# A change to a kernel

A Trainium2 kernel in Tile for eight cores. Each change is traced through the code before it is run; then its result is given, and at the end why.

## The inputs

From the reference program:

~~~python
kernel_name = 'mk_adj_resnorm_d1_adj_r2_ab6410'
_drawn_inputs = setup_float32
def setup_float32(seed: int=0):
    np.random.seed(seed)
    _w = jnp.asarray
    def _rec_inputs():
        import jax
        import jax.numpy as jnp
        _gk = jax.random.key(0)
        x = 7.22e-05 + 1 * jax.random.normal(jax.random.fold_in(_gk, 1), (8, 2048, 128), jnp.float32)
        _a = jax.random.bernoulli(jax.random.fold_in(_gk, 2), 0.0078125, (2048, 2048))
        _a = jnp.logical_or(_a, jnp.swapaxes(_a, -1, -2))
        _a = jnp.logical_or(_a, jnp.eye(2048, dtype=bool))
        _af = _a.astype(jnp.float32)
        _af = _af * jax.random.uniform(jax.random.fold_in(_gk, 3), (2048, 2048), jnp.float32, 0.05, 0.119748)
        adj = _af
        return (x, adj)
    x, adj = _rec_inputs()
    def _L0_gnn_setup():
        import jax, jax.numpy as jnp
        import numpy as np
        B, N, F_IN, F_OUT = (8, 2048, 128, 128)
        key = jax.random.key(0)
        k1, k2, k3 = jax.random.split(key, 3)
        H = jax.random.normal(k1, (B, N, F_IN), dtype=jnp.float32)
        W = jax.random.normal(k2, (F_IN, F_OUT), dtype=jnp.float32) * (1.0 / np.sqrt(F_IN))
        A = jax.random.normal(k3, (N, N), dtype=jnp.float32) * (1.414 * np.sqrt(2.0 / (N + N)))
        return {'H': H, 'W': W, 'A': A}
    _L0_gnn_all = _L0_gnn_setup()
    _L0_gnn_in = {k: v for k, v in _L0_gnn_all.items() if k in ('W',)}
    del _L0_gnn_all
    return {'x': x, 'adj': adj, 'L0_gnn_W': _L0_gnn_in['W']}
def setup_float32(seed=0):
    import zlib
    import numpy as np
    out = dict(_drawn_inputs(seed))
    spreads = {}
    factors = {}
    for name, (base, spread) in spreads.items():
        noise = np.random.default_rng([zlib.crc32(name.encode()), seed]).standard_normal(out[name].shape)
        drawn = base * np.exp(spread * noise) if base else spread * noise
        out[name] = jnp.asarray(drawn.astype(out[name].dtype))
    for name, factor in factors.items():
        out[name] = (out[name] * factor).astype(out[name].dtype)
    return out
def setup_inputs():
    return {k: jnp.asarray(v).astype(jnp.bfloat16) for k, v in setup_float32(0).items()}
~~~

## The kernel

This version passes the check below.

~~~python
import concourse.bass as bass
from concourse import mybir
from concourse.libnrt import PhysicalAddress
from concourse.masks import make_identity
from concourse.replica_groups import get_dma_mask_from_physical, logical_to_physical_core_id
BF = mybir.dt.bfloat16
F32 = mybir.dt.float32
ALU = mybir.AluOpType
ACTF = mybir.ActivationFunctionType
AXX = mybir.AxisListType.X
ENG = mybir.EngineType
XORDER = [0, 1, 2, 3, 7, 4, 5, 6]
ORDERED = {ENG.PE, ENG.Activation, ENG.DVE, ENG.Pool}
B, N, F = 8, 2048, 128
R = 8
ROWS = N // R
EPS = 1e-5
TINY = 1.5e-35
def input_shard_spec():
    return {}
def kernel(tc, ins, outs):
    nc = tc.nc
    x, adj, w = ins["x"], ins["adj"], ins["L0_gnn_W"]
    out = outs[0]
    pid_v = nc.vector.partition_id()
    with (
        tc.sbuf_pool(name="const", bufs=1) as const,
        tc.sbuf_pool(name="work", bufs=3) as work,
        tc.sbuf_pool(name="xpool", bufs=4) as xpool,
        tc.psum_pool(name="psum", bufs=5) as psum,
        tc.psum_pool(name="psumz", bufs=2) as psumz,
        tc.psum_pool(name="psum1", bufs=1) as psum1,
    ):
        with tc.manual_schedule(engines=ORDERED):
            arow = [None] + [const.tile([128, 2, 256], BF, name=f"arow{d}") for d in range(1, 5)]
            acol = [const.tile([128, 2, 256], BF, name=f"acol{d}") for d in range(5)]
            srx = {d: const.tile([128, 2, 256], BF, name=f"srx{d}") for d in range(5, 8)}
            xb = {b: xpool.tile([128, 8, 256], BF, name="xb") for b in XORDER[:4]}
            w_sb = const.tile([128, 128], BF, name="w_sb")
            mine = const.tile([128, 4, 2], F32, name="mine")
            def x_pieces(b, k):
                cuts = {0, 8, 8 - k if k else 4}
                if b == 0:
                    cuts |= {4, 2} if k == 4 else {4, 6} if k == 0 else {4}
                cuts = sorted(cuts)
                return [(lo, hi, (k + lo) % 8) for lo, hi in zip(cuts[:-1], cuts[1:])]
            def x_load(b, k, lo, hi, j):
                xv = x[b].rearrange("(j p t) f -> p j (t f)", t=2, p=128)
                nc.sync.dma_start(out=xb[b][:, lo:hi, :], in_=xv[:, j : j + hi - lo, :])
            ident = const.tile([128, 128], BF, name="ident")
            make_identity(nc, ident[:])
            for arm in tc.SwitchCoreId([ENG.SP, ENG.Pool], n=128):
                k = arm.logical % 8
                own = slice(k * ROWS, (k + 1) * ROWS)
                def load_row(d):
                    j = (k + d) % 8
                    nc.sync.dma_start(
                        out=arow[d][:],
                        in_=adj[own, j * ROWS : (j + 1) * ROWS].rearrange("(h q) m -> q h m", h=2),
                    )
                def load_col(d, eng):
                    j = (k + d) % 8
                    eng.dma_start(
                        out=acol[d][:],
                        in_=adj[j * ROWS : (j + 1) * ROWS, own].rearrange("(p t) n -> p t n", t=2),
                    )
                for d in (2, 3, 4):
                    load_col(d, nc.gpsimd)
                load_col(0, nc.sync)
                load_row(1)
                load_col(1, nc.sync)
                for d in (2, 3, 4):
                    load_row(d)
                x_load(0, k, *x_pieces(0, k)[0])
            yall = [const.tile([128, R, 2, 128], BF, name=f"yall{b}") for b in range(B)]
            dext = const.tile([128, 18, 4, 2], F32, name="dext")
            with tc.collective(
                replica_groups=[list(range(8))], shared_outs=[dext[:]] + [t[:] for t in srx.values()] + [t[:] for t in yall],
                sems=5 + B
            ) as cc:
                dsem, *ysem = cc.sems
                rsem = {d: ysem.pop() for d in (5, 6, 7)}
                wz = const.tile([128, 512], BF, name="wz")
                nc.vector.memset(wz[:], 0.0)
                ones = const.tile([128, 1], BF, name="ones")
                nc.vector.memset(ones[:], 1.0)
                warm = const.tile([128, 1], F32, name="warm")
                nc.vector.memset(warm[:], 1.0)
                nc.scalar.activation(warm[:], warm[:], ACTF.Sqrt)
                dyn = const.tile([128, 8], F32, name="dyn")
                nc.vector.memset(dyn[:, bass.ds(pid_v, 1)], 1.0)
                zwarm = psumz.tile([128, 512], F32, name="z")
                for _ in range(5):
                    nc.tensor.matmul(zwarm[:], lhsT=wz[:, 0:128], rhs=wz[:], start=True, stop=True)
                sraw = [const.tile([128, 2, 256], BF, name=f"sraw{d}") for d in range(5)]
                dps = psum1.tile([128, 2], F32, name="dps")
                def s_tile(dst, d, t, first=True):
                    for s in range(2):
                        if d == 0:
                            blk, o = acol[0][:, s, :], dst.rearrange("p (q s) -> p s q", s=2)[:, s, :]
                        else:
                            blk, o = arow[d][:, s, :], dst[:, s * 128 : (s + 1) * 128]
                        nc.tensor.matmul(
                            o,
                            lhsT=blk.rearrange("q (p t) -> q t p", t=2)[:, t, :],
                            rhs=ident[:],
                            start=(first and s == 0),
                            stop=False,
                            skip_group_check=True,
                        )
                    nc.tensor.matmul(
                        dst,
                        lhsT=ident[:],
                        rhs=acol[d][:, t, :],
                        start=False,
                        stop=True,
                        skip_group_check=True,
                    )
                def relu(d, t, sps):
                    part = mine[:, 3 - d, t : t + 1] if 1 <= d <= 3 else None
                    if t == 0:
                        nc.scalar.activation(sraw[d][:, t, :], sps, ACTF.Relu, accum_out=part)
                    elif part is None:
                        nc.vector.tensor_scalar(sraw[d][:, t, :], sps, 0.0, None, op0=ALU.max)
                    else:
                        nc.vector.tensor_scalar(sraw[d][:, t, :], sps, 0.0, 0.0, op0=ALU.max, op1=ALU.add, accum_out=part)
                def row_sums(d, t):
                    for s in range(2):
                        nc.tensor.matmul(
                            dps[:, s : s + 1],
                            lhsT=sraw[d][:, t, :].rearrange("p (q s) -> p s q", s=2)[:, s, :],
                            rhs=ones[:],
                            start=(d == 0 and t == 0 and s == 0),
                            stop=(d == 4 and t == 1),
                            skip_group_check=True,
                        )
                def send_blocks():
                    for arm in tc.SwitchCoreId([ENG.Pool], n=128):
                        rank = arm.logical % 8
                        base = arm.logical - rank
                        phys = [logical_to_physical_core_id(base + r, arm.node_id_4) for r in range(8)]
                        for e in (1, 2, 3):
                            to = phys[(rank + e) % 8]
                            dst = PhysicalAddress.from_phys(to, node_id=arm.node_id_4)
                            cc.remote_dma(
                                srx[8 - e][:].rearrange("p t n -> p (t n)"),
                                sraw[e][:].rearrange("p t n -> p (t n)"),
                                remote_sem=rsem[8 - e],
                                pid=dst.pnc,
                                routing_id=dst.rid,
                                dma_engine_mask=get_dma_mask_from_physical(phys[rank], to),
                            )
                todo = []
                for d, t in [(d, t) for d in range(5) for t in range(2)]:
                    sps = psum.tile([128, 512], F32, name="ps")
                    s_tile(sps[:, 0:256], d, t)
                    relu(d, t, sps[:, 0:256])
                    todo.append((d, t))
                    if (d, t) == (3, 1):
                        send_blocks()
                    if len(todo) > 3:
                        row_sums(*todo.pop(0))
                nc.vector.tensor_copy(w_sb[:, 0:2], sraw[4][:, 1, 0:2])
                while todo:
                    row_sums(*todo.pop(0))
                nc.vector.tensor_scalar(mine[:, 3, :], dps[:], TINY, None, op0=ALU.max)
                inc = cc.remote_dma_broadcast_einops(
                    dext[:, 3:11].rearrange("p r e s -> p r (e s)"),
                    mine[:].rearrange("p e s -> p (e s)"),
                    remote_sem=dsem,
                    repeat="R p f -> S p R f",
                )
                for arm in tc.SwitchCoreId([ENG.SP], n=128):
                    k = arm.logical % 8
                    nc.sync.dma_start(out=w_sb[:], in_=w[:, :])
                    for b in XORDER[:4]:
                        for piece in x_pieces(b, k)[(1 if b == 0 else 0) :]:
                            x_load(b, k, *piece)
                late = {}
                for arm in tc.SwitchCoreId([ENG.Pool], n=128):
                    rank = arm.logical % 8
                    base = arm.logical - rank
                    phys = [logical_to_physical_core_id(base + r, arm.node_id_4) for r in range(8)]
                    for e in (1, 2, 3):
                        mask = get_dma_mask_from_physical(phys[(rank - e) % 8], phys[rank])
                        cc.wait_inc(rsem[8 - e], bin(mask).count("1"), acquire=[srx[8 - e][:]])
                spair = [psum.tile([128, 512], F32, name="ps") for _ in range(3)]
                for d in (7, 6, 5):
                    for t in range(2):
                        late[d, t] = spair[d - 5][:, t * 256 : (t + 1) * 256]
                        for s in range(2):
                            nc.tensor.matmul(
                                late[d, t].rearrange("p (q s) -> p s q", s=2)[:, s, :],
                                lhsT=srx[d][:, s, :].rearrange("q (p t) -> q t p", t=2)[:, t, :],
                                rhs=ident[:],
                                start=(t == 0 and s == 0),
                                stop=(t == 1 and s == 1),
                                skip_group_check=True,
                            )
                cc.wait_inc(dsem, inc, acquire=[dext[:]])
                nc.scalar.copy(dext[:, 0:3], dext[:, 8:11])
                nc.vector.tensor_copy(dext[:, 11:18], dext[:, 3:10])
                drot = const.tile([128, 8, 2], F32, name="drot")
                win = dext[:].rearrange("p i e s -> p (i e s)")[:, bass.ds(pid_v * 8, 88)]
                gath = bass.AP(
                    win.tensor,
                    win.offset,
                    [list(win.ap[0]), [8, 8], [1, 2], [10, 4]],
                    runtime_checks=win.runtime_checks,
                )
                nc.vector.tensor_reduce(drot[:], gath, axis=AXX, op=ALU.add)
                crot = const.tile([128, 16], F32, name="crot")
                dsq = const.tile([128, 16], F32, name="dsq")
                nc.scalar.activation(dsq[:], drot[:].rearrange("p d s -> p (d s)"), ACTF.Sqrt)
                nc.vector.reciprocal(crot[:], dsq[:])
                sp = [const.tile([128, 2, 256], BF, name=f"sp{d}") for d in range(8)]
                dinv = const.tile([128, 2], F32, name="dinv")
                ndinv = const.tile([128, 2], F32, name="ndinv")
                dsafe = const.tile([128, 2], F32, name="dsafe")
                epsd = const.tile([128, 2], F32, name="epsd")
                wneg = const.tile([128, 128], BF, name="wneg")
                ORDER = [(d % 8, t) for d in range(1, 9) for t in range(2)]
                on_act = {(2, 0), (3, 1), (4, 1), (5, 0), (6, 0), (7, 0)}
                for d, t in ORDER:
                    c = crot[:, 2 * d + t : 2 * d + t + 1]
                    if d >= 5:
                        if (d, t) in on_act:
                            nc.scalar.activation(sp[d][:, t, :], late[d, t], ACTF.Copy, scale=c)
                        else:
                            nc.vector.tensor_scalar(sp[d][:, t, :], late[d, t], c, None, op0=ALU.mult)
                    elif d == 0:
                        nc.gpsimd.tensor_scalar(sp[d][:, t, :], sraw[d][:, t, :], c, None, op0=ALU.mult)
                    elif (d, t) in on_act:
                        nc.scalar.activation(sp[d][:, t, :], sraw[d][:, t, :], ACTF.Copy, scale=c)
                    else:
                        nc.vector.tensor_scalar(sp[d][:, t, :], sraw[d][:, t, :], c, None, op0=ALU.mult)
                    if (d, t) == (4, 0):
                        nc.vector.scalar_tensor_tensor(
                            dsafe[:], drot[:, 0, :], TINY, drot[:, 0, :], op0=ALU.is_le, op1=ALU.add
                        )
                    if (d, t) == (4, 1):
                        nc.scalar.activation(dinv[:], dsafe[:], ACTF.Sqrt)
                    if (d, t) == (6, 1):
                        nc.vector.tensor_scalar(ndinv[:], dinv[:], -1.0, None, op0=ALU.mult)
                    if d == 0:
                        dg = sp[0][:, t, :].rearrange("p (q s) -> p s q", s=2)[:, t, :]
                        nc.vector.scalar_tensor_tensor(dg, ident[:], ndinv[:, t : t + 1], dg, op0=ALU.mult, op1=ALU.add)
                nc.vector.tensor_scalar(epsd[:], dsafe[:], EPS, None, op0=ALU.mult)
                nc.scalar.mul(wneg[:], w_sb[:], -1.0)
                def main(zs, b, rhs, order):
                    for d, t in order:
                        nc.tensor.matmul(
                            zs,
                            lhsT=xb[b][:, d, t * 128 : (t + 1) * 128],
                            rhs=rhs(sp[d][:, t, :]),
                            start=((d, t) == ORDER[0]),
                            stop=((d, t) == ORDER[-1]),
                        )
                def scaled_x(b):
                    xd = (const if b == B - 1 else work).tile([128, 2, 128], F32, name="xd7" if b == B - 1 else "xd")
                    for s in range(2):
                        nc.scalar.activation(
                            xd[:, s, :], xb[b][:, 0, s * 128 : (s + 1) * 128], ACTF.Copy, scale=dinv[:, s : s + 1]
                        )
                    return xd
                def finish(b, z, zt, lo, hi, act_norm):
                    pr = slice(lo, hi)
                    nc.scalar.copy(zt[:, 2 * lo : 2 * hi], z[:, 0 : 2 * (hi - lo)])
                    yield
                    ops = psum.tile([128, 512], F32, name="ps")
                    for s in range(2):
                        nc.tensor.matmul(
                            ops[0:hi, s * 128 : (s + 1) * 128],
                            lhsT=zt[:].rearrange("f (q s) -> f s q", s=2)[:, s, 0:hi],
                            rhs=wneg[:],
                            start=(s == 0),
                            stop=True,
                            skip_group_check=True,
                        )
                    h = work.tile([128, 2, 128], BF, name="h")
                    st = work.tile([128, 2, 6], F32, name="st")
                    mv = work.tile([128, 2, 2], F32, name="mv")
                    rstd = work.tile([128, 2], F32, name="rstd")
                    nc.vector.scalar_tensor_tensor(
                        h[pr].rearrange("p s o -> p (s o)"),
                        ops[pr, 0:256],
                        0.0,
                        xds[b][pr].rearrange("p s o -> p (s o)"),
                        op0=ALU.max,
                        op1=ALU.add,
                    )
                    for s in range(2):
                        nc.vector.bn_stats(st[pr, s, :], h[pr, s, :])
                    for s in range(2):
                        nc.vector.bn_aggr(mv[pr, s, :], st[pr, s, :])
                    yield
                    for s in range(2):
                        nc.scalar.activation(
                            rstd[pr, s : s + 1], mv[pr, s, 1:2], ACTF.Sqrt, bias=epsd[pr, s : s + 1]
                        )
                    nc.vector.reciprocal(rstd[pr], rstd[pr])
                    if act_norm:
                        nmr = work.tile([128, 2], F32, name="nmr")
                        nc.vector.scalar_tensor_tensor(
                            nmr[pr], mv[pr, :, 0], -1.0, rstd[pr], op0=ALU.mult, op1=ALU.mult
                        )
                    for s in range(2):
                        if act_norm:
                            nc.scalar.activation(
                                yall[b][pr, 0, s, :],
                                h[pr, s, :],
                                ACTF.Identity,
                                scale=rstd[pr, s : s + 1],
                                bias=nmr[pr, s : s + 1],
                            )
                        else:
                            nc.vector.tensor_scalar(
                                yall[b][pr, 0, s, :],
                                h[pr, s, :],
                                mv[pr, s, 0:1],
                                rstd[pr, s : s + 1],
                                op0=ALU.subtract,
                                op1=ALU.mult,
                            )
                    yield
                units = [(b, 0, 128) for b in XORDER[:4]] + [(B - 1, 0, 64)]
                units += [(b, 0, 128) for b in XORDER[5:]] + [(B - 1, 64, 128)]
                zt7 = const.tile([128, 256], BF, name="zt7")
                xds = {units[0][0]: scaled_x(units[0][0])}
                pend = None
                for i, (b, lo, hi) in enumerate(units):
                    z = psumz.tile([128, 512], F32, name="z")
                    zs = z[:, 0 : 2 * (hi - lo)]
                    rhs = lambda v: v[:, 2 * lo : 2 * hi]
                    early = 5 if hi - lo == 128 else 8
                    main(zs, b, rhs, ORDER[:early])
                    if pend is not None:
                        next(pend)
                        if hi - lo == 128:
                            next(pend)
                    main(zs, b, rhs, ORDER[early:])
                    zt = work.tile([128, 256], BF, name="zt") if hi - lo == 128 else zt7
                    cur = finish(b, z, zt, lo, hi, False)
                    next(cur)
                    if i + 4 < 8:
                        nb = XORDER[i + 4]
                        xb[nb] = xpool.tile([128, 8, 256], BF, name="xb")
                        for arm in tc.SwitchCoreId([ENG.SP], n=128):
                            for piece in x_pieces(nb, arm.logical % 8):
                                x_load(nb, arm.logical % 8, *piece)
                    if i + 1 < len(units) and units[i + 1][0] not in xds:
                        xds[units[i + 1][0]] = scaled_x(units[i + 1][0])
                    if i == len(units) - 1:
                        next(cur)
                        next(pend)
                        next(cur)
                    elif hi - lo < 128:
                        next(pend)
                    pend = cur
                outv = out.rearrange("b (r q s) o -> b q r (s o)", r=R, s=2)
                for arm in tc.SwitchCoreId([ENG.Pool, ENG.SP], n=128):
                    rank = arm.logical % 8
                    base = arm.logical - rank
                    phys = [logical_to_physical_core_id(base + k, arm.node_id_4) for k in range(8)]
                    if rank == 0:
                        cc.wait_entry_barrier(synchronizes=[])
                        total = sum(bin(get_dma_mask_from_physical(phys[k], phys[0])).count("1") for k in range(1, 8))
                        for (b, lo, hi), sem in zip(units, ysem):
                            cc.wait_inc(sem, total, acquire=[yall[b][lo:hi]])
                            nc.sync.dma_start(
                                out=outv[b][lo:hi], in_=yall[b][lo:hi].rearrange("q r s o -> q r (s o)")
                            )
                    else:
                        root = PhysicalAddress.from_phys(phys[0], node_id=arm.node_id_4)
                        for (b, lo, hi), sem in zip(units, ysem):
                            cc.remote_dma(
                                yall[b][lo:hi, rank].rearrange("q s o -> q (s o)"),
                                yall[b][lo:hi, 0].rearrange("q s o -> q (s o)"),
                                remote_sem=sem,
                                pid=root.pnc,
                                routing_id=root.rid,
                                dma_engine_mask=get_dma_mask_from_physical(phys[rank], phys[0]),
                            )
~~~

## The check

Each version is built for the chip and then run in the instruction-level simulator with its race detector on. The run must end, and the outputs must be finite and agree with the reference within bounds. A version can fail by a data race, a semaphore race, a deadlock, NaN or inf, wrong values, a read of memory that it has not written, or a refusal by the build. The simulator fills memory that was never written with NaN and refuses most reads of bytes that still belong to an earlier tile. Tile gives a tile its slot at its first write; tiles of one tag take their slots in the order in which the code first writes them, while other ready work may be reordered; a deadlock over slots is found when the kernel is built.

## Change 1, to the kernel above

~~~diff
--- before.py
+++ after.py
@@ -76,10 +76,11 @@
             dext = const.tile([128, 18, 4, 2], F32, name="dext")
             with tc.collective(
                 replica_groups=[list(range(8))], shared_outs=[dext[:]] + [t[:] for t in srx.values()] + [t[:] for t in yall],
-                sems=5 + B
+                sems=6 + B
             ) as cc:
                 dsem, *ysem = cc.sems
                 rsem = {d: ysem.pop() for d in (5, 6, 7)}
+                lsem = ysem.pop()
                 wz = const.tile([128, 512], BF, name="wz")
                 nc.vector.memset(wz[:], 0.0)
                 ones = const.tile([128, 1], BF, name="ones")
@@ -146,6 +147,7 @@
                                 srx[8 - e][:].rearrange("p t n -> p (t n)"),
                                 sraw[e][:].rearrange("p t n -> p (t n)"),
                                 remote_sem=rsem[8 - e],
+                                local_sem=lsem,
                                 pid=dst.pnc,
                                 routing_id=dst.rid,
                                 dma_engine_mask=get_dma_mask_from_physical(phys[rank], to),
~~~

### Trace

1. Hunk 1: `sems=5 + B` becomes `sems=6 + B`, and `lsem = ysem.pop()` is added after the `rsem` line. It touches the semaphore list that `dsem`, `rsem`, `lsem` and `ysem` share. Hunk 2: `local_sem=lsem` is added to `cc.remote_dma` in `send_blocks`, which sends `sraw[1..3]` to `srx[7..5]` on peers. No tile, PSUM bank, pool tag, shape or index changes.

2. Does the pop steal a semaphore from an output unit? Before, 13 semaphores gave one `dsem` and 12 in `ysem`. Three pops left 9. After, 14 give `dsem` and 13, three pops leave 10, and `lsem` leaves 9. `units` holds 4 from `XORDER[:4]`, 1 for `(7, 0, 64)`, 3 from `XORDER[5:]` and 1 for `(7, 64, 128)`, so 9. Every unit in `zip(units, ysem)` has its own semaphore. With indices 0 to 13, `dsem` is 0, `rsem[5]` 13, `rsem[6]` 12, `rsem[7]` 11, `lsem` 10 and `ysem` 1 to 9. The count closes.

3. Do all cores agree on which semaphore is which? The unpack and pops sit outside every `SwitchCoreId` arm, and the program is traced once. `rsem[8 - e]` on a sender is therefore the same entry as on its receiver. `lsem` is incremented on the sender's own side, as its name says, and is never passed as a `remote_sem`. This also closes.

4. The total is one more than before, against 256 semaphores per NeuronCore. Tile's 27 processors take 27 and the collective 14. The runtime's reserved number is not printed, but one extra is far from any limit the printed code shows.

5. Can a wait be met by the wrong increment? The waits on collective semaphores are `cc.wait_inc(rsem[8 - e], ...)`, `cc.wait_inc(dsem, inc, ...)` and the root's `cc.wait_inc(sem, total, ...)` over indices 1 to 9. None names index 10. On rank 0 the trips are e=1 to rank 1 into `srx[7]`, e=2 to rank 2 into `srx[6]`, e=3 to rank 3 into `srx[5]`; all three add to `lsem`. On rank 7 the targets are 0, 1 and 2, and again all three add to `lsem`. The Trainium skill's page on DMA warns that DMAs in flight sharing one semaphore can satisfy an intermediate wait from mixed completions. Here three do share `lsem`, yet there is no threshold at all, so that hazard has no reader.

6. Does anything depend on the local completion? If naming `lsem` took the send's completion out of Tile's tracking, an overwrite of `sraw[1..3]` could run into a read in flight. `sraw` is allocated as `const.tile([128, 2, 256], BF, name=f"sraw{d}")`, five names with one slot each. Its writers are the branches of `relu`, which for d=1 to 3 run before `send_blocks()` at `(3, 1)`. After it come only reads: `row_sums`, the `sp` scaling, and `tensor_copy(w_sb[:, 0:2], sraw[4][:, 1, 0:2])`, which reads another block. No later tile takes these names. No write-after-read hazard exists.

7. Does the send still wait for its source? `sraw[e]` remains the source operand, written on ScalarE for t=0 and VectorE for t=1. The changed argument is a completion target, not an operand, so the printed read-after-write dependency is the same. The receiver is still gated by `rsem` with `bin(mask).count("1")` for the mask of `phys[(rank - e) % 8]` to `phys[rank]`, the same core pair that the sender uses. `late` matmuls read `srx` after those acquires.

8. Is the orphan increment itself a fault? No `wait_inc(lsem, ...)` exists anywhere, so the value on `lsem` is left unread. If the end of `tc.collective` clears its semaphores, a clear and the three late increments could lack an order, which would be a semaphore race. The lines that would do this, and any builder rule that a local semaphore must be awaited, are left out. The Trainium skill does not say. Nothing printed clears `lsem` or waits on it, so no conflict follows from the printed lines.

9. Deadlock is not added: no wait is new, and the Pool queue keeps its order of sends, broadcast, then the `rsem` waits. PSUM and slots are untouched, and no arithmetic changes.

10. Weighing: the semaphore count balances at 9 units and 9 `ysem`, the `sraw` source is never rewritten, and delivery stays gated by `rsem`. The riskiest new access is the unwaited increment of `lsem`; it closes only as far as the printed lines reach, since no line waits on or clears index 10. A pass is forecast, with a semaphore race at the collective's exit as the chief remaining doubt.

Verdict before the run: it passes the check (chance of passing: 57 in 100).

### Result

The version failed with a semaphore race.

~~~text
concourse.bass_interp.WorkerRaceCondition: Worker process crashed during simulation: 2 (exit code 1), 3 (exit code 1), 4 (exit code 1), 5 (exit code 1), 6 (exit code 1), 7 (exit code 1), 8 (exit code 1)
Worker 2 raised bass_rust.SemaphoreRace: Pool (I-10444) clears semaphore 111:collective_10_88 from 40 to 0 but is not ordered after these increments of it, which may then land after it:
Pool (I-1517) (incremented it to 16)
Pool (I-1518) (incremented it to 32)
Pool (I-1519) (incremented it to 40)
(The other workers' errors are in this exception's `raised`, and on stderr.)
~~~

## Trying a fix

Step 8 names this fault. Semaphore 111, `collective_10_88`, is `lsem`, index 10; Pool I-10444 clears it from 40 to 0, unordered after the three sends' increments I-1517 to I-1519 (16, 16 and 8). A repair can announce their sum, so the kernel's end waits for it.

~~~diff
--- before.py
+++ after.py
@@ -141,6 +141,8 @@
                         base = arm.logical - rank
                         phys = [logical_to_physical_core_id(base + r, arm.node_id_4) for r in range(8)]
+                        sent = 0
                         for e in (1, 2, 3):
                             to = phys[(rank + e) % 8]
+                            sent += bin(get_dma_mask_from_physical(phys[rank], to)).count("1")
                             dst = PhysicalAddress.from_phys(to, node_id=arm.node_id_4)
                             cc.remote_dma(
@@ -153,4 +155,5 @@
                                 dma_engine_mask=get_dma_mask_from_physical(phys[rank], to),
                             )
+                        cc.wait_inc(lsem, sent, acquire_for_writing=[sraw[e][:] for e in (1, 2, 3)])
                 todo = []
                 for d, t in [(d, t) for d in range(5) for t in range(2)]:
~~~

Each arm announces one total for its three sends, and the end of the kernel waits for it before the clear. Nothing later writes `sraw[1]` to `sraw[3]`, so no later write of them waits, and likely no deadlock is added. The increments 16, 16 and 8 fit one count per engine in the mask, but that equality is inferred from worker 2 alone. Arms with different totals are padded at the join. A wrong local count is the main risk. Chance of passing: 85 in 100.

The patched version passed the check.

The run confirms that announcing one total for the three sends orders the clear, and that the masks' counts match in sum what the three sends add, which the forecast had inferred; the patched version was not run on a chip. It cures the fault and keeps all of the change. The `acquire_for_writing` list guards no write, since nothing later writes `sraw[1]` to `sraw[3]`. The printed code shows no other `local_sem` to mend.

## Why change 1 failed

The deciding rule comes from how the tools work and from the message: the end of a Tile kernel waits for every announced count, `cc.wait_inc` does the announcing, and the clear must be ordered after every increment. Before the change the sends named no `local_sem`, and the `rsem`, `dsem` and `ysem` counts were announced on the cores that receive them.

On a chip no output would be harmed by this, as no line reads `lsem` and the blocks are gated by `rsem`, so only the checker objects (not run).

The trace in hindsight. Step 8 reached the fault: "a clear and the three late increments could lack an order". It then set it aside because "Nothing printed clears `lsem`", and step 10 forecast a pass. Step 5's "that hazard has no reader" holds for the waits it asks about, but a clear needs an order too, with no reader present.

The clearing line is indeed not printed. The printed asymmetry was usable: `dsem`, each `rsem` and, on the root, each of the 9 `ysem` have a `cc.wait_inc` on the core that receives the increments; `lsem` alone receives increments with none. The patched version removes that asymmetry.

Step 9's "then the `rsem` waits" on the Pool queue is loose: by default `cc.wait_inc` itself executes nothing and only declares a count, though arms with different totals are padded at the join. The counts of step 2 (9 units, 9 `ysem`, `lsem` at index 10) recount correctly.

To carry over. When a change adds increments to a collective's semaphore, as a `local_sem` or a `remote_sem`, check that the core on which they land announces the full count with `cc.wait_inc`, or that something else orders the clear at the end after them, even if no buffer needs protecting.
